# Re-timed first stage of the two-layer GNN kernel: sync-queue bias loads, scalar-engine table step, and the vector engine's tail, one-hot and gather-pacing schedule

A Trainium2 kernel in raw Bass, reviewed for correctness before it was run.

## The reference

~~~python
import numpy as np
import jax
import jax.numpy as jnp
def _softmax(x, axis=-1):
    return jax.nn.softmax(x, axis=axis)
def _gelu(x):
    return jax.nn.gelu(x, approximate=True)
def _silu(x):
    return jax.nn.silu(x)
def _sigmoid(x):
    return jax.nn.sigmoid(x)
def _layernorm(x, axis=-1, eps=1e-05):
    m = jnp.mean(x, axis=axis, keepdims=True)
    v = jnp.var(x, axis=axis, keepdims=True)
    return (x - m) / jnp.sqrt(v + eps)
def _scatter_add(tgt, idx, src, axis=0):
    return tgt.at[idx].add(src)
def _segment_sum(src, seg, n):
    return jax.ops.segment_sum(src, seg, n)
kernel_name = 'mk_gnn_resnorm_d2_gnn_r32_81ebd7'
def setup_inputs(seed: int=0):
    np.random.seed(seed)
    _w = jnp.asarray
    def _rec_inputs():
        import jax
        import jax.numpy as jnp
        _gk = jax.random.key(seed)
        x = -0.0002117 + 1 * jax.random.normal(jax.random.fold_in(_gk, 1), (3125, 256), jnp.float32)
        _s = jax.random.randint(jax.random.fold_in(_gk, 2), (25000,), 0, 3125, jnp.int32)
        _d = jax.random.randint(jax.random.fold_in(_gk, 3), (25000,), 0, 3125, jnp.int32)
        _loop = jnp.arange(3125, dtype=jnp.int32)
        src = jnp.concatenate([_s, _d, _loop])
        dst = jnp.concatenate([_d, _s, _loop])
        _o = jnp.argsort(dst, stable=True)
        src = src[_o]
        dst = dst[_o]
        edge_attr_64 = 0.000279952 + 1.00013 * jax.random.normal(jax.random.fold_in(_gk, 12), (53125, 64), jnp.float32)
        edge_weight = jax.random.uniform(jax.random.fold_in(_gk, 14), (53125,), jnp.float32, 0.0, 0.03125)
        return (x, src, dst, edge_attr_64, edge_weight)
    x, src, dst, edge_attr_64, edge_weight = _rec_inputs()
    def _L0_gnn_setup():
        import jax, jax.numpy as jnp
        import numpy as np
        N_NODES = 3125
        N_EDGES = 100000
        DIM = 256
        LEAKY_SLOPE = 0.2
        EPS = 1e-12
        key = jax.random.key(seed)
        ks = jax.random.split(key, 8)
        embeddings = jax.random.normal(ks[0], (N_NODES, DIM), dtype=jnp.float32)
        edge_src = jax.random.randint(ks[1], (N_EDGES,), 0, N_NODES, dtype=jnp.int32)
        edge_dst = jax.random.randint(ks[2], (N_EDGES,), 0, N_NODES, dtype=jnp.int32)
        edge_val = jax.random.uniform(ks[3], (N_EDGES,), dtype=jnp.float32) / 32.0
        scale = 1.0 / np.sqrt(DIM)
        W1 = jax.random.normal(ks[4], (DIM, DIM), dtype=jnp.float32) * scale
        b1 = jax.random.normal(ks[5], (DIM,), dtype=jnp.float32) * 0.01
        W2 = jax.random.normal(ks[6], (DIM, DIM), dtype=jnp.float32) * scale
        b2 = jax.random.normal(ks[7], (DIM,), dtype=jnp.float32) * 0.01
        return {'embeddings': embeddings, 'edge_src': edge_src, 'edge_dst': edge_dst, 'edge_val': edge_val, 'W1': W1, 'b1': b1, 'W2': W2, 'b2': b2}
    _L0_gnn_all = _L0_gnn_setup()
    _L0_gnn_in = {k: v for k, v in _L0_gnn_all.items() if k in ('W1', 'b1', 'W2', 'b2')}
    del _L0_gnn_all
    def _L1_gnn_setup():
        import jax, jax.numpy as jnp
        import numpy as np
        N = 3125
        E = 10000
        CIN = 256
        EDIM = 64
        EEMB = 256
        H = 1024
        LN_EPS = 1e-05
        def _ln(x, g, b):
            m = jnp.mean(x, axis=-1, keepdims=True)
            v = jnp.var(x, axis=-1, keepdims=True)
            return (x - m) * jax.lax.rsqrt(v + LN_EPS) * g + b
        key = jax.random.key(seed)
        ks = jax.random.split(key, 16)
        def w(k, i, o):
            return (jax.random.normal(k, (i, o), jnp.float32) / np.sqrt(i)).astype(jnp.float32)
        return {'x': jax.random.normal(ks[0], (N, CIN), jnp.float32), 'edge_index': jax.random.randint(ks[1], (2, E), 0, N, dtype=jnp.int64), 'edge_attr': jax.random.normal(ks[2], (E, EDIM), jnp.float32), 'eps': jnp.float32(0.0), 'ee_w1': w(ks[3], EDIM, EEMB), 'ee_b1': jnp.zeros((EEMB,), jnp.float32), 'ee_w2': w(ks[4], EEMB, CIN), 'ee_b2': jnp.zeros((CIN,), jnp.float32), 'w1': w(ks[5], CIN, H), 'b1': jnp.zeros((H,), jnp.float32), 'g1': jnp.ones((H,), jnp.float32), 'be1': jnp.zeros((H,), jnp.float32), 'w2': w(ks[6], H, H), 'b2': jnp.zeros((H,), jnp.float32), 'g2': jnp.ones((H,), jnp.float32), 'be2': jnp.zeros((H,), jnp.float32), 'w3': w(ks[7], H, CIN), 'b3': jnp.zeros((CIN,), jnp.float32), 'bn_g': jnp.ones((CIN,), jnp.float32), 'bn_b': jnp.zeros((CIN,), jnp.float32)}
    _L1_gnn_all = _L1_gnn_setup()
    _L1_gnn_in = {k: v for k, v in _L1_gnn_all.items() if k in ('eps', 'ee_w1', 'ee_b1', 'ee_w2', 'ee_b2', 'w1', 'b1', 'g1', 'be1', 'w2', 'b2', 'g2', 'be2', 'w3', 'b3', 'bn_g', 'bn_b')}
    del _L1_gnn_all
    return {'x': x, 'src': src, 'dst': dst, 'edge_attr_64': edge_attr_64, 'edge_weight': edge_weight, 'L0_gnn_W1': _L0_gnn_in['W1'], 'L0_gnn_b1': _L0_gnn_in['b1'], 'L0_gnn_W2': _L0_gnn_in['W2'], 'L0_gnn_b2': _L0_gnn_in['b2'], 'L1_gnn_eps': _L1_gnn_in['eps'], 'L1_gnn_ee_w1': _L1_gnn_in['ee_w1'], 'L1_gnn_ee_b1': _L1_gnn_in['ee_b1'], 'L1_gnn_ee_w2': _L1_gnn_in['ee_w2'], 'L1_gnn_ee_b2': _L1_gnn_in['ee_b2'], 'L1_gnn_w1': _L1_gnn_in['w1'], 'L1_gnn_b1': _L1_gnn_in['b1'], 'L1_gnn_g1': _L1_gnn_in['g1'], 'L1_gnn_be1': _L1_gnn_in['be1'], 'L1_gnn_w2': _L1_gnn_in['w2'], 'L1_gnn_b2': _L1_gnn_in['b2'], 'L1_gnn_g2': _L1_gnn_in['g2'], 'L1_gnn_be2': _L1_gnn_in['be2'], 'L1_gnn_w3': _L1_gnn_in['w3'], 'L1_gnn_b3': _L1_gnn_in['b3'], 'L1_gnn_bn_g': _L1_gnn_in['bn_g'], 'L1_gnn_bn_b': _L1_gnn_in['bn_b']}
def reference(x, src, dst, edge_attr_64, edge_weight, L0_gnn_W1, L0_gnn_b1, L0_gnn_W2, L0_gnn_b2, L1_gnn_eps, L1_gnn_ee_w1, L1_gnn_ee_b1, L1_gnn_ee_w2, L1_gnn_ee_b2, L1_gnn_w1, L1_gnn_b1, L1_gnn_g1, L1_gnn_be1, L1_gnn_w2, L1_gnn_b2, L1_gnn_g2, L1_gnn_be2, L1_gnn_w3, L1_gnn_b3, L1_gnn_bn_g, L1_gnn_bn_b):
    import jax
    import jax.numpy as jnp
    def _L0_gnn_ref(embeddings, edge_src, edge_dst, edge_val, W1, b1, W2, b2):
        import jax, jax.numpy as jnp
        import numpy as np
        N_NODES = 3125
        N_EDGES = 100000
        DIM = 256
        LEAKY_SLOPE = 0.2
        EPS = 1e-12
        ego_emb = embeddings @ W1.T + b1
        messages = edge_val[:, None] * embeddings[edge_src]
        neighbor_emb = jax.ops.segment_sum(messages, edge_dst, num_segments=embeddings.shape[0])
        interaction_emb = neighbor_emb * embeddings
        side_emb = (neighbor_emb + interaction_emb) @ W2.T + b2
        out = ego_emb + side_emb
        out = jnp.where(out >= 0, out, LEAKY_SLOPE * out)
        norm = jnp.sqrt(jnp.sum(out * out, axis=1, keepdims=True))
        return out / jnp.maximum(norm, EPS)
    def _L1_gnn_ref(x, edge_index, edge_attr, eps, ee_w1, ee_b1, ee_w2, ee_b2, w1, b1, g1, be1, w2, b2, g2, be2, w3, b3, bn_g, bn_b):
        import jax, jax.numpy as jnp
        import numpy as np
        N = 3125
        E = 10000
        CIN = 256
        EDIM = 64
        EEMB = 256
        H = 1024
        LN_EPS = 1e-05
        def _ln(x, g, b):
            m = jnp.mean(x, axis=-1, keepdims=True)
            v = jnp.var(x, axis=-1, keepdims=True)
            return (x - m) * jax.lax.rsqrt(v + LN_EPS) * g + b
        n = x.shape[0]
        sl = jnp.arange(n, dtype=edge_index.dtype)
        ei = jnp.concatenate([edge_index, jnp.stack([sl, sl], axis=0)], axis=1)
        ea = jnp.concatenate([edge_attr, jnp.zeros((n, edge_attr.shape[1]), edge_attr.dtype)], axis=0)
        src, dst = (ei[0], ei[1])
        e = jax.nn.relu(ea @ ee_w1 + ee_b1) @ ee_w2 + ee_b2
        msg = x[src] + e
        agg = jax.ops.segment_sum(msg, dst, num_segments=n)
        h = (1.0 + eps) * x + agg
        h = jax.nn.relu(_ln(h @ w1 + b1, g1, be1))
        h = jax.nn.relu(_ln(h @ w2 + b2, g2, be2))
        y = h @ w3 + b3
        out = x + y
        out = _ln(out, bn_g, bn_b)
        return jax.nn.relu(out)
    edge_index = jnp.stack([src, dst])
    x = _layernorm(x + _L0_gnn_ref(x, src, dst, edge_weight, L0_gnn_W1, L0_gnn_b1, L0_gnn_W2, L0_gnn_b2), axis=-1)
    x = _layernorm(x + _L1_gnn_ref(x, edge_index, edge_attr_64, L1_gnn_eps, L1_gnn_ee_w1, L1_gnn_ee_b1, L1_gnn_ee_w2, L1_gnn_ee_b2, L1_gnn_w1, L1_gnn_b1, L1_gnn_g1, L1_gnn_be1, L1_gnn_w2, L1_gnn_b2, L1_gnn_g2, L1_gnn_be2, L1_gnn_w3, L1_gnn_b3, L1_gnn_bn_g, L1_gnn_bn_b), axis=-1)
    return x
_drawn_inputs = setup_inputs
def setup_inputs(seed=0):
    import zlib
    import numpy as np
    out = dict(_drawn_inputs(seed))
    spreads = {'L1_gnn_ee_b1': (0.0, 0.281),
     'L1_gnn_ee_b2': (0.0, 0.1),
     'L1_gnn_b1': (0.0, 2.0),
     'L1_gnn_g1': (1.0, 0.2),
     'L1_gnn_be1': (0.0, 0.332),
     'L1_gnn_b2': (0.0, 0.1),
     'L1_gnn_g2': (1.0, 0.2),
     'L1_gnn_be2': (0.0, 0.301),
     'L1_gnn_b3': (0.0, 0.1),
     'L1_gnn_bn_g': (1.0, 0.2),
     'L1_gnn_bn_b': (0.0, 0.1)}
    factors = {'edge_weight': 8.0,
     'L0_gnn_b1': 64.0,
     'L0_gnn_W2': 8.0,
     'L0_gnn_b2': 64.0,
     'L0_gnn_W1': 5.928}
    for name, (base, spread) in spreads.items():
        noise = np.random.default_rng([zlib.crc32(name.encode()), seed]).standard_normal(out[name].shape)
        drawn = base * np.exp(spread * noise) if base else spread * noise
        out[name] = jnp.asarray(drawn.astype(out[name].dtype))
    for name, factor in factors.items():
        out[name] = (out[name] * factor).astype(out[name].dtype)
    return out
~~~

## The kernel before

This version passed the check below.

Parts that the change does not touch are left out, as marked.

~~~python
from contextlib import ExitStack
import concourse.bass as bass
from concourse import mybir
F32 = mybir.dt.float32
F32R = mybir.dt.float32r
I32 = mybir.dt.int32
ALU = mybir.AluOpType
ACT = mybir.ActivationFunctionType
AX_X = mybir.AxisListType.X
N, E, D, ED, H = 3125, 53125, 256, 64, 1024
P = 128
BLOCKS = -(-N // P)
TILES = E // N
LAST_ROWS = N - (BLOCKS - 1) * P
LAST_TILES = -(-E // P) - (BLOCKS - 1) * TILES
ROWS_PADDED = BLOCKS * P
EDGES_PADDED = BLOCKS * TILES * P
EDGES = [1, 4]
PAIRS = [(0, 2), (2, 2), (4, 2), (6, 2), (8, 2), (10, 2), (12, 2), (14, 2), (16, 1)]
NP = len(PAIRS)
LAST_PAIRS = LAST_TILES // 2
ABSENT = (BLOCKS - 2) * P
ZERO_ROW = ROWS_PADDED
assert LAST_TILES % 2 == 0
LEAD = 3
AHEAD = 4
ENDING = 3
CHUNKS = [(0, 6), (6, 6), (12, 5)]
KD = D // 128
KH = H // 128
ROWS, LOW = 33, 32
LN_EPS = 1e-5
NORM_EPS = 1e-12
SLOPE = 0.2
SUMS = 10
# ... lines 36 to 39 left out
class Near:
    skewed = True
    def __init__(self, edge):
        self.edge = edge
        self.steps = [(-1, TILES - edge, edge), (0, 0, 4)] + [(0, j, m) for j, m in PAIRS[2:]] + [(1, 0, edge)]
        self.slot = [0]
        for _, _, m in self.steps:
# ... lines 47 to 50 left out
    def row_free(self, p, k):
        if p == 0:
            return 0
        if k < 2:
            return SUMS * (p - 1) + 2
        if PAIRS[k][0] + PAIRS[k][1] <= TILES - self.edge:
            return 0 if p == 1 and k >= LAST_PAIRS else SUMS * (p - 1) + k + 1
        return SUMS if p == 1 else SUMS * p + 1
    def slot_free(self, q, k):
        if isinstance(q, int) and q == 0:
            return 0
        if k < 2:
            return SUMS * (q - 1) + 2
        if PAIRS[k][0] + PAIRS[k][1] <= TILES - self.edge:
            return SUMS * (q - 1) + k + 1
        return SUMS * q + 1
OH_SLOTS = TILES + 2 * EDGES[-1]
OH_GROUPS = [(0, 0), (1, 1), (2, 3), (4, 5), (6, 8), (9, 9)]
# ... lines 69 to 113 left out
def gnn_program(nc, x, xT, src, dst, weight, attrT, w1T, w2T, bias01, bias02, eps_in, ee_w1, ee_b1row, ee_b1,
                ee_w2, ee_b2, m_w1, m_b1, m_g1, m_be1, m_w2, m_b2, m_g2, m_be2, m_w3, m_b3, bn_g, bn_b,
                ident_in, out):
    x1_dram = nc.dram_tensor("x1_dram", (ROWS_PADDED, D), F32).ap()
    hbase_dram = nc.dram_tensor("hbase_dram", (ROWS_PADDED, D), F32).ap()
    table_dram = nc.dram_tensor("table_dram", (ROWS_PADDED + 1, 2 * D), F32).ap()
    with ExitStack() as keep:
        def sb(name, shape, dt, ctx=keep):
            return ctx.enter_context(nc.sbuf_tensor(name, shape, dt))
        def psum(name, shape, ctx):
            return ctx.enter_context(nc.psum_tensor(name, shape, F32))
        def sem(name, ctx=keep):
            return ctx.enter_context(nc.semaphore(name))
# ... lines 127 to 139 left out
        with ExitStack() as ca:
# ... lines 141 to 216 left out
            high = ma("high")
            message = ma("message")
            oh_ready = ma("oh_ready")
            summed = ma("summed")
# ... lines 221 to 234 left out
            DD = 11
            DA = 5
            X_READ, TABLE_MADE, HB_MADE = 4, 10, 11
            N_CONST = 16 * 14
# ... lines 239 to 258 left out
        with ExitStack() as cb:
            def s2(name, shape, dt):
                return sb(name, shape, dt, cb)
            def m2(name):
                return sem(name)
            def place(address):
                assert nc.sbuf_base <= address
                if nc.sbuf_base < address:
# ... lines 267 to 274 left out
            ident_r = s2("ident_r", [P, P], F32R)
            place(raw_base + 8 * 4 * D)
            bias = s2("bias", [P, 2 * H + D], F32)
            w3_high = s2("w3_high", [128, KH, D], F32R)
# ... lines 279 to 283 left out
            bng, bnb = s2("bng", [P, D], F32), s2("bnb", [P, D], F32)
            place(msg_base + 8 * 16 * D)
            w2_high = s2("w2_high", [128, KH, H], F32R)
            source_oh = w2_high[:, 3:5, :].rearrange("p a (j n) -> p (a j) n", n=2 * P)
            place(msg_base + 16 * 16 * D)
            assert nc.sbuf_base + LAST_TILES * 8 * D <= early_end
            grow = s2("grow", [P, TILES, 2 * D], F32R)
# ... lines 291 to 338 left out
            FIRST_Z, LATE_Z = 5, 6
            AHEAD_GROUPS = 3
            SPLIT_SUM = 3
            LATE = 1
            LATE_SUM = 6
            LAST_SUM = SUMS - 1
            LN = 5
            FIN = 11
# ... lines 347 to 350 left out
            N_SPLIT = len(pieces)
            HALVES = 2 * N_SPLIT
# ... lines 353 to 358 left out
            LAST = BLOCKS - 1
# ... lines 360 to 379 left out
        def _(sp):
# ... lines 381 to 436 left out
            def store_hb(b, par):
                wait(sp, hb_stored, 16 * b)
                sp.nop(nofuse=True)
                after(sp, dd_of, b, HB_MADE)
                sp.nop(nofuse=True)
                sp.dma_start(rows(hbase_dram, b), hb[par][:, :]).then_inc(hb_stored, 16)
# ... lines 443 to 449 left out
            def second_stage():
# ... lines 451 to 458 left out
                def store(p, b):
# ... lines 460 to 463 left out
                    else:
                        sp.dma_start(rows(out, b), res[:, :]).then_inc(out_stored, 16)
                def load_bias(layer):
                    source, width = ((m_b1, H), (m_b2, H), (m_b3, D))[layer]
                    sp.dma_start(bias[:, layer * H:layer * H + width], source).then_inc(bias_in[layer], 16)
# ... lines 469 to 476 left out
                    if exists(i - 1):
                        load_x1(i - 1, block_at(i - 1))
                    if exists(i - 2):
                        store(i - 2, block_at(i - 2))
                def near():
                    enter()
                    for i in range(3):
                        iteration(i)
                    with sp.Fori(3, BLOCKS - 1) as i:
                        iteration(i)
                    sp.wait_ge(h_ready, BLOCKS)
                    sp.nop(nofuse=True)
                    sp.dma_start(hbx[:, :], rows(x1_dram, block_at(LAST))).then_inc(x1_last_in, 16)
                    load_x1(LAST - 1, block_at(LAST - 1))
                    for p in range(LAST - 2, BLOCKS):
                        store(p, block_at(p))
                def general():
                    for layer in range(3):
                        load_bias(layer)
                    enter()
                    def general_block(b):
                        load_hb(b, b)
                        load_x1(b, b)
                        store(b, b)
                    general_block(0)
                    with sp.Fori(1, BLOCKS - 1) as b:
                        general_block(b)
                    general_block(BLOCKS - 1)
                return load_bias, near, general
            load_bias, second_near, second_general = second_stage()
            with sp.If(lvl > 0):
                load_xs(0)
                load_xT(0)
                sp.wait_ge(zero_made, 1)
                for b in range(BLOCKS - 2, BLOCKS):
                    sp.dma_start(rows(table_dram, b), s_r[:, :]).then_inc(zero_stored, 16)
                sp.dma_start(table_dram[ZERO_ROW:ZERO_ROW + 1, :], s_r[0:1, :]).then_inc(zero_stored, 16)
                for c in range(3):
                    load_near_attr(1, c)
                weights = [(load_w2, k) for k in range(KH)] + [(load_w1, k) for k in range(KD)]
                weights += [(load_w3, k) for k in range(2)]
                for b in range(1, BLOCKS - 1):
                    load_near_attr(b + 1, 0)
                    load_xs(b)
                    load_near_attr(b + 1, 1)
                    load_xr(b - 1)
                    if not is_last(b + 1):
                        load_near_attr(b + 1, 2)
                    load_xT(b)
                    if exists(b - 2):
                        store(b - 2, b % 2)
                    if 3 <= b < 3 + len(weights):
                        load, k = weights[b - 3]
                        load(k)
                load_xs(BLOCKS - 1)
                load_xr(BLOCKS - 2)
                load_xT(BLOCKS - 1)
                store_table(BLOCKS - 3, 0)
                load_xr(BLOCKS - 1)
                sp.wait_ge(message, NP * (BLOCKS - 1))
                for layer in range(3):
                    load_bias(layer)
                store_hb(BLOCKS - 3, 0)
                store_table(BLOCKS - 2, 1)
                put_table(BLOCKS - 1, 0)
                store_hb(BLOCKS - 2, 1)
                store_hb(BLOCKS - 1, 0)
                second_near()
            with sp.Else():
                sp.wait_ge(prep, 3)
                sp.dma_start(table_dram[ZERO_ROW:ZERO_ROW + 1, :].rearrange("r (k n) -> (r k) n", n=P),
                             zero_oh[0:2 * D // P, :]).then_inc(zero_stored, 16)
                for c in range(3):
                    sp.wait_ge(attr_in[c], 16)
                for k in range(KH):
                    load_w2(k)
                for k in range(KD):
                    load_w1(k)
                for k in range(2):
                    load_w3(k)
                def general_block(b):
                    load_xs(b)
                    load_xT(b)
                    load_xr(b)
                    with sp.Fori(0, BLOCKS) as n:
                        for c in range(3):
                            sp.wait_ge(message, NP * (b * BLOCKS + n) + 3 * c + 3)
                            load_attr(n, c)
                    store(b, 0)
                general_block(0)
                with sp.Fori(1, BLOCKS) as b:
                    general_block(b)
                second_general()
            sp.wait_ge(out_stored, 16 * BLOCKS)
        @block.gpsimd
        def _(pool):
            pool.iota(lane[:, :], [[1, 3 * P]], base=-P, channel_multiplier=0,
                      allow_small_or_imprecise_dtypes=True).then_inc(pool_ready, 1)
            pool.iota(base[:, :], [[P, BLOCKS], [0, TILES]], base=0, channel_multiplier=0,
                      allow_small_or_imprecise_dtypes=True).then_inc(pool_ready, 1)
            pool.wait_ge(src_in, 16)
            def stage_idx(n, c):
                j0, m = CHUNKS[c]
                pool.tensor_copy(idx[c][:, :], src_all[:, tile_cols(n, j0, m)]).then_inc(idx_ready[c], 1)
            def gather_chunk(q, c):
                j0, m = CHUNKS[c]
                pool.wait_ge(idx_ready[c], q + 1)
                pool.nop(nofuse=True)
                for j in range(j0, j0 + m):
                    if j % 2 == 0:
                        pool.wait_ge(message, NP * q + j // 2 + 1)
                        pool.nop(nofuse=True)
                    pool.indirect_dma_start(
                        out=raw[:, j, :], out_offset=None, in_=x,
                        in_offset=bass.IndirectOffsetOnAxis(ap=idx[c][:, j - j0:j - j0 + 1], axis=0),
                    ).then_inc(gathered[j], 16)
# ... lines 593 to 600 left out
            def near_gathers(q):
                for j in range(LAST_TILES if is_last(q) else TILES):
                    if j % 2 == 0:
                        pool.wait_ge(message, NP * (q - 1) + j // 2 + 1)
                        pool.nop(nofuse=True)
                    pool.indirect_dma_start(
# ... lines 607 to 615 left out
            def general_program():
                for j in range(TILES):
                    pool.wait_ge(gathered[j], 16)
                def general_block(b):
                    with pool.Fori(0, BLOCKS) as n:
                        q = b * BLOCKS + n
                        for c in range(3):
                            pool.wait_ge(message, NP * q + 3 * c + 3)
                            stage_idx(n, c)
                            gather_chunk(q, c)
# ... lines 626 to 717 left out
        def _(pe):
# ... lines 719 to 725 left out
            def edge_layer(q, k, start=0):
                j0, m = PAIRS[k]
                pe.wait_ge(attr_in[k // 3], 16 * (q + 1 + (1 if start else 0)))
                wait(pe, message, start + NP * q + k - 2)
                for j in range(j0, j0 + m):
                    mm = pe.matmul(ps_e[k % 3][:, (j - j0) * D:(j - j0 + 1) * D],
# ... lines 732 to 738 left out
            def near_step(path, b, c, bank):
# ... lines 740 to 744 left out
                if 2 <= c <= NP - 1:
                    pe.wait_ge(message, NP * b + c + 1)
                elif c == 1:
                    pe.wait_ge(message, NP * b + 2)
                elif c == SUMS - 1:
                    pe.wait_ge(message, NP * (b + 1) + (path.edge + 1) // 2)
                for j in range(j0, j0 + m):
                    mm = add_tile(bank, j, path.slot[c] + j - j0, c == first and j == j0,
# ... lines 753 to 760 left out
            def products(b, part):
# ... lines 762 to 778 left out
                else:
                    if k == 0 and edge_bank(b) is ps_w:
                        after(pe, dd_of, b - 1, HB_MADE)
                    elif k == 0:
                        pe.wait_ge(message, NP * (BLOCKS - 1) + b - (BLOCKS - 3) + 1)
                    if k == 0:
                        pe.matmul(edge_bank(b)[:, 0:D], ones0[:, :], bias1[:, :], start=True, stop=False)
# ... lines 786 to 831 left out
            def general_program():
# ... lines 833 to 836 left out
                def general_block(b):
# ... lines 838 to 842 left out
                    with pe.Fori(0, BLOCKS) as n:
                        q = b * BLOCKS + n
                        for k, (j0, m) in enumerate(PAIRS):
                            edge_layer(q, k, NP)
                            pe.wait_ge(oh_ready, NP * q + k + 1)
                            pe.wait_ge(message, NP * (q + 1) + k + 1)
                            for j in range(j0, j0 + m):
                                mm = add_tile(0, j, j, False, False)
# ... lines 851 to 857 left out
            def second_stage():
# ... lines 859 to 1098 left out
                def general_program():
# ... lines 1100 to 1103 left out
                    def general_block(b):
# ... lines 1105 to 1109 left out
                        with pe.Fori(0, BLOCKS) as n:
                            q = b * BLOCKS + n
                            for k, (j0, m) in enumerate(PAIRS):
                                pe.wait_ge(oh2_ready, NP * q + k + 1)
                                for j in range(j0, j0 + m):
# ... lines 1115 to 1138 left out
                second_general()
            choose(pe, lvl, near_stages, general_stages)
        @block.scalar
        def _(act):
            act.wait_ge(prep, 2)
            act.activation(warm[:, :], ln_eps[:, :], ACT.Sqrt)
            act.wait_ge(weight_in, 16)
            act.wait_ge(level_ready, 1)
            lvl = act.value_load(level[0:1, 0:1])
            def weight_highs(first, end):
                for whole, high_part, _ in pieces[first:end]:
                    act.activation(high_part, whole, ACT.Copy).then_inc(w_high, 1)
            def highs(path, q, n, k):
                j0, m = PAIRS[k]
                wait(act, summed, path.slot_free(q, k))
                for j in range(j0, j0 + m):
                    act.wait_ge(gathered[j], 16 * (q + (2 if path is General else 1)))
                    act.activation(msg[:, j, 0, 0:D], raw[:, j, :], ACT.Copy,
                                   scale=w_sb[:, tile_cols(n, j)])
                act.wait_ge(edge_net, NP * q + k + 1)
                act.activation(msg[:, j0:j0 + m, 0, D:2 * D],
                               ps_e[k % 3][:, 0:m * D].rearrange("p (j d) -> p j d", d=D),
                               ACT.Relu).then_inc(high, 1)
            def turned(b):
                act.wait_ge(s_turned, b + 1)
                wait(act, edge_dense, b)
                act.activation(sT[:, :], ps_t[:, 0:4 * P], ACT.Copy).then_inc(sT_ready, 1)
            def leak(b):
                act.wait_ge(dense, b + 1)
                after(act, dd_of, b - 1, 1)
                act.activation(ol[:, :], ps_d[:, 0:D], ACT.Copy, scale=SLOPE).then_inc(da_of(b)[0], 1)
            def norm(b):
                made, at = da_of(b)
                after(act, dd_of, b, 1)
                act.activation(sq[:, :], o[:, :], ACT.Square, accum_out=st[:, 0:1]).then_inc(made, 1)
                act.wait_ge(made, at + 2)
                act.activation(st[:, 1:2], st[:, 0:1], ACT.Sqrt).then_inc(made, 1)
            def deviation(b):
                after(act, dd_of, b, 6)
                act.activation(st[:, 5:6], st[:, 4:5], ACT.Sqrt, bias=ln_eps[:, :]).then_inc(da_of(b)[0], 1)
            def table_high(b, par):
                after(act, dd_of, b, 9)
                act.activation(table[par][:, 0, :], tb[:, :], ACT.Copy).then_inc(da_of(b)[0], 1)
            def near_block(path, b, par):
                for s in range(NP):
                    q, k = (b, s + LEAD) if s + LEAD < NP else (b + 1, s + LEAD - NP)
                    if has_pair(q, k) and not (is_last(q) and k >= LEAD - 1):
                        highs(path, q, q, k)
                    if exists(b - 2) and s == 0:
                        norm(b - 2)
                    if exists(b - 1) and s == 3:
                        turned(b - 1)
                    if exists(b - 2) and s == 4:
                        deviation(b - 2)
                    if exists(b - 2) and s == 5:
                        table_high(b - 2, par)
                    if exists(b - 1) and s == 7:
                        leak(b - 1)
            def near_program(path):
                for k in range(LEAD):
                    highs(path, 0, 0, k)
                for b in range(BLOCKS - 2):
                    near_block(path, b, b % 2)
                before, last = BLOCKS - 2, BLOCKS - 1
                near_block(path, before, 1)
                norm(before - 1)
                highs(path, last, last, 2)
                turned(before)
                deviation(before - 1)
                highs(path, last, last, 3)
                table_high(before - 1, 0)
                leak(before)
                norm(before)
                act.wait_ge(w_in, 16 * (KD + KH + 2))
                act.wait_ge(edge_net, NP * last + LAST_PAIRS)
                turned(last)
                deviation(before)
                leak(last)
                table_high(before, 1)
                norm(last)
                weight_highs(0, 1)
                deviation(last)
                weight_highs(1, 2)
                table_high(last, 0)
                act.wait_ge(counted, 1)
                act.activation(counts, ps_sum[1][:, 0:2 * P], ACT.Copy).then_inc(counts_copied, 1)
                weight_highs(2, 6)
            def general_program():
                def general_block(b):
                    with act.Fori(0, BLOCKS) as n:
                        for k in range(NP):
                            highs(General, b * BLOCKS + n, n, k)
                    turned(b)
                    leak(b)
                    norm(b)
                    deviation(b)
                    table_high(b, 0)
                general_block(0)
                with act.Fori(1, BLOCKS) as b:
                    general_block(b)
            def second_stage():
                def enter():
                    for layer in range(3):
                        act.wait_ge(bias_in[layer], 16)
                    act.wait_ge(banks_written, 1)
                    act.wait_ge(consts2, 96)
                def open_z(layer, b, n):
                    wait(act, zn_ready[layer][n], b)
                    at = layer * H + n * 512
# ... lines 1248 to 1435 left out
        def _(dve):
# ... lines 1437 to 1469 left out
            def constants():
# ... lines 1471 to 1489 left out
                dve.wait_ge(prep, n_prep + 13)
            def near_oh(path, b, c, half=None):
                if c not in near_sum_steps(b):
                    return
# ... lines 1494 to 1507 left out
            def low_edge(k):
                j0, m = PAIRS[k]
                dve.scalar_tensor_tensor(msg[:, j0:j0 + m, 1, D:2 * D],
                                         ps_e[k % 3][:, 0:m * D].rearrange("p (j d) -> p j d", d=D), 0.0,
                                         msg[:, j0:j0 + m, 0, D:2 * D].bitcast(F32), ALU.max, ALU.subtract)\
                   .then_inc(message, 1)
            def take_s(b, steps, bank):
                dve.wait_ge(summed, steps)
                dve.wait_ge(xs_in, 16 * (b + 1))
                wait(dve, s_turned, b)
                dve.scalar_tensor_tensor(s_r[:, 0:D], xs[:, :], 1.0, ps_sum[bank][:, 0:D], ALU.add, ALU.mult)
                dve.tensor_tensor(s_r[:, D:2 * D], ps_sum[bank][:, D:2 * D], r0[:, :], ALU.add).then_inc(s_ready, 1)
            def tail(b, n, par, lag=1):
                made, at = dd_of(b)
                act_made, act_at = da_of(b)
                if n == 1:
                    dve.wait_ge(dense, b + 1)
                    dve.wait_ge(act_made, act_at + 1)
                    ins = dve.tensor_tensor(o[:, :], ps_d[:, 0:D], ol[:, :], ALU.max)
                elif n == 2:
                    dve.wait_ge(act_made, act_at + 3)
                    ins = dve.tensor_scalar(st[:, 2:3], st[:, 1:2], NORM_EPS, None, ALU.max)
                elif n == 3:
                    dve.wait_ge(made, at + 2)
                    ins = dve.reciprocal(st[:, 3:4], st[:, 2:3])
                elif n == X_READ:
                    dve.wait_ge(made, at + 3)
                    dve.wait_ge(xr_in, 16 * (b + 1))
                    ins = dve.scalar_tensor_tensor(y[:, :], o[:, :], st[:, 3:4], xr[:, :], ALU.mult, ALU.add)
                elif n == 5:
                    dve.wait_ge(made, at + 4)
                    ins = dve.bn_stats(bn6[:, :], y[:, :])
                elif n == 6:
                    dve.wait_ge(made, at + 5)
                    dve.nop(nofuse=True)
                    ins = dve.bn_aggr(st[:, 3:5], bn6[:, :])
                elif n == 7:
                    dve.wait_ge(act_made, act_at + 4)
                    ins = dve.reciprocal(st[:, 6:7], st[:, 5:6])
                elif n == 8:
                    dve.wait_ge(made, at + 7)
                    wait(dve, x1_stored, 16 * (b - lag))
                    wait(dve, table_stored, 16 * (b - lag))
                    ins = dve.tensor_scalar(x1[par][:, :], y[:, :], st[:, 3:4], st[:, 6:7], ALU.subtract, ALU.mult)
                elif n == 9:
                    dve.wait_ge(made, at + 8)
                    ins = dve.tensor_tensor(tb[:, :], x1[par][:, :], eb2[:, :], ALU.add)
                elif n == TABLE_MADE:
                    dve.wait_ge(act_made, act_at + DA)
                    ins = dve.tensor_tensor(table[par][:, 1, :], tb[:, :], table[par][:, 0, :].bitcast(F32),
                                            ALU.subtract)
                else:
                    dve.wait_ge(made, at + 8)
                    dve.wait_ge(edge_dense, b + 1)
                    wait(dve, hb_stored, 16 * (b - lag))
                    ins = dve.scalar_tensor_tensor(hb[par][:, :], x1[par][:, :], eps_t[:, :], edge_bank(b)[:, 0:D],
                                                   ALU.mult, ALU.add)
                ins.then_inc(made, 1)
            TAIL_1 = {(8, 1): 1}
            TAIL_2 = {(1, 1): 2, (1, 2): 3, (2, 0): 4, (3, 1): 5, (3, 2): 6, (4, 1): 7, (4, 2): 8, (4, 3): 9,
                      (6, 0): 10, (7, 1): 11}
            def follow(q, k):
                tiles = TILES * q + PAIRS[k][0] + PAIRS[k][1] + AHEAD
                if not isinstance(q, int) or tiles <= TILES * (BLOCKS - 1) + LAST_TILES:
                    dve.wait_ge(issued, tiles)
            def near_block(path, b, bank, places=range(NP)):
                def fill(s, place):
                    if exists(b - 1) and (s, place) in TAIL_1:
                        tail(b - 1, TAIL_1[s, place], 1 - bank)
                    if exists(b - 2) and (s, place) in TAIL_2:
                        tail(b - 2, TAIL_2[s, place], bank)
                for s in places:
                    q, k = (b, s + LEAD) if s + LEAD < NP else (b + 1, s + LEAD - NP)
                    j0, m = PAIRS[k]
                    if has_pair(q, k):
                        follow(q, k)
                    if s <= 5:
                        near_oh(path, b, s + 3)
                    if s == 5:
                        near_oh(path, b, SUMS - 1)
                    if s >= 6 and exists(b + 1):
                        if s == 6:
                            near_oh(path, b + 1, 0)
                        if s <= 7:
                            near_oh(path, b + 1, 1, s - 6)
                        else:
                            near_oh(path, b + 1, 2)
                    if has_pair(q, k):
                        dve.wait_ge(high, NP * q + k + 1)
                        for j in range(j0, j0 + m):
                            low_neighbour(q, j)
                    fill(s, 0)
                    if has_pair(q, k):
                        low_edge(k)
                    for place in range(1, 4):
                        fill(s, place)
                    if s == 1 and exists(b - 1):
                        take_s(b - 1, SUMS * b, 1 - bank)
            def near_program(path):
                dve.memset(s_r[:, :], 0.0).then_inc(zero_made, 1)
                for k in range(LEAD):
                    dve.wait_ge(high, k + 1)
                    for j in range(PAIRS[k][0], PAIRS[k][0] + PAIRS[k][1]):
                        low_neighbour(0, j)
                    low_edge(k)
                near_oh(path, 0, 1)
                near_oh(path, 0, 2)
                near_block(path, 0, 0)
                constants()
                dve.wait_ge(zero_stored, 48)
                for b in range(1, BLOCKS - 2):
                    near_block(path, b, b % 2)
                before, last = BLOCKS - 2, BLOCKS - 1
                near_block(path, before, 1, range(NP - 1))
                def messages(k):
                    dve.wait_ge(high, NP * last + k + 1)
                    low_neighbour(last, 2 * k)
                    low_neighbour(last, 2 * k + 1)
                    low_edge(k)
                def tails(b, first, end):
                    for n in range(first, end):
                        tail(b, n, b % 2)
                tails(before - 1, 1, 2)
                take_s(before, SUMS * last, 1)
                tails(before - 1, 2, 7)
                near_oh(path, last, 2)
                near_oh(path, last, 3)
                messages(2)
                tails(before - 1, 7, 10)
                messages(3)
                tails(before - 1, 10, 11)
                tails(before, 1, 2)
                take_s(last, SUMS * BLOCKS, 0)
                dve.tensor_copy(ident_r[:, :], ident[:, :]).then_inc(prep2, 3)
                tails(before, 2, 7)
                tails(before - 1, 11, DD + 1)
                tails(before, 7, 10)
                tails(last, 1, 2)
                tails(before, 10, 11)
                tails(last, 2, 7)
                tails(before, 11, DD + 1)
                tails(last, 7, DD + 1)
            def general_program():
                constants()
                dve.memset(bad[0:1, 0:1, 0:1, 0:1], 0.0).then_inc(message, NP)
                def general_block(b):
                    with dve.Fori(0, BLOCKS) as n:
                        q = b * BLOCKS + n
                        for k, (j0, m) in enumerate(PAIRS):
                            dve.wait_ge(summed, NP * q + k + 1)
                            equal(dve, oh[:, j0:j0 + m, :], lane[:, P:2 * P], dst2[:, tile_cols(n, j0, m)], m)\
                                .then_inc(oh_ready, 1)
                            dve.wait_ge(high, NP * q + k + 1)
                            for j in range(j0, j0 + m):
                                low_neighbour(n, j)
                            low_edge(k)
                    dve.wait_ge(oh_ready, NP * BLOCKS * (b + 1))
                    dve.tensor_scalar(dst_f[:, :, :], dst_f[:, :, :], float(-P), None, ALU.add)\
                       .then_inc(rel_ready, 1)
                    dve.wait_ge(rel_ready, b + 1)
                    take_s(b, NP * BLOCKS * (b + 1) + NP, 0)
                    for n in range(1, DD + 1):
                        tail(b, n, 0, 0)
                general_block(0)
                with dve.Fori(1, BLOCKS) as b:
                    general_block(b)
            def second_stage():
                def enter():
                    dve.memset(zero2[:, :], 0.0).then_inc(prep2, 1)
# ... lines 1677 to 1689 left out
                dst2 = dst_f[:, :, :].rearrange("p b j -> p (b j)")
                def near_oh(path, p, group):
                    steps = [c for c in range(OH_GROUPS[group][0], OH_GROUPS[group][1] + 1) if c in sum_steps_at(p)]
                    if not steps:
# ... lines 1694 to 1799 left out
                def iteration(path, i):
                    if exists(i - 2):
                        finish1(i - 2)
                    if exists(i + 1) and exists(i):
                        for group in range(AHEAD_GROUPS, len(OH_GROUPS)):
                            near_oh(path, i + 1, group)
                    if exists(i):
                        h_low(i)
# ... lines 1808 to 1825 left out
                    if exists(i + 2):
                        near_oh(path, i + 2, 0)
                    split(1, i - 1, 1)
                    split(0, i, 0)
                    if exists(i + 2):
                        near_oh(path, i + 2, 1)
                    split(0, i, 1)
                    if exists(i + 2):
                        near_oh(path, i + 2, 2)
                    if exists(i + 1):
                        take_h(i + 1, SUMS * (i + 2), i + 1)
                def late_iteration(path, i):
                    for group in range(3):
                        near_oh(path, i + 1, group)
                    h_low(i)
                    near_oh(path, i + 1, 3)
                    stats(1, i - 1, 0)
                    stats(1, i - 1, 1)
# ... lines 1844 to 1851 left out
                    for group in range(4, len(OH_GROUPS)):
                        near_oh(path, i + 1, group)
                    split(1, i - 1, 0)
                    split(1, i - 1, 1)
# ... lines 1856 to 1861 left out
                    for group in range(AHEAD_GROUPS):
                        near_oh(path, i + 2, group)
                def scalars(layer, b):
                    aggregate(mv[layer][:, 0:2], bs[layer][:, :, :], ln[layer], LN * b + 2)
# ... lines 1866 to 1899 left out
                def first_block(path):
# ... lines 1901 to 1909 left out
                    normalize(0, 0)
                    near_oh(path, 1, 0)
                    near_oh(path, 1, 1)
                    weight_lows_from_copies(14, 15)
                    split(0, 0, 0)
                    split(0, 0, 1)
                    weight_lows_from_copies(15, LAYER_2)
                    for group in range(2, len(OH_GROUPS)):
                        near_oh(path, 1, group)
                    weight_lows_from_copies(LAYER_2, HALVES)
                    dve.wait_ge(consts2, 96)
# ... lines 1921 to 1929 left out
                def general_program():
# ... lines 1931 to 1935 left out
                    def general_block(b):
                        with dve.Fori(0, BLOCKS) as n:
                            q = b * BLOCKS + n
                            for k, (j0, m) in enumerate(PAIRS):
                                dve.wait_ge(sum_done, NP * q + k + 1)
                                equal(dve, oh[:, j0:j0 + m, :], lane[:, P:2 * P], dst2[:, tile_cols(n, j0, m)], m)\
# ... lines 1942 to 1971 left out
def build_arrays(inputs):
    import numpy as np
    a = {k: np.asarray(v) for k, v in inputs.items()}
    def col(v, fill):
        padded = np.full(EDGES_PADDED, fill, v.dtype)
        padded[:E] = v
        return np.ascontiguousarray(padded.reshape(BLOCKS * TILES, P).T)
# ... lines 1979 to 2002 left out
def kernel(**inputs):
# ... lines 2004 to 2007 left out
    for name, a in build_arrays(inputs).items():
        arrays[f"in_{name}"] = a
        args.append(nc.dram_tensor(f"in_{name}", a.shape, mybir.dt.from_np(a.dtype), kind="ExternalInput").ap())
    args.append(nc.dram_tensor("out", (N, D), F32, kind="ExternalOutput").ap())
# ... lines 2012 to 2014 left out
~~~

## The change

The change rebalances the first stage so that the vector engine delivers edge messages earlier and the per-block normalisation tail fills later gaps. The one-hot tiles of a block's first sum step and several tail steps move to other places in the step loop, and the scalar engine's table step moves with them. The three bias loads are issued earlier, once the raw tiles they overlay are free. The block whose loop stops one step short gets its last tail step explicitly.

~~~diff
--- before.py
+++ after.py
@@ -527,16 +527,16 @@
                         store(b - 2, b % 2)
                     if 3 <= b < 3 + len(weights):
                         load, k = weights[b - 3]
                         load(k)
+                sp.wait_ge(message, NP * (BLOCKS - 1))
+                for layer in range(3):
+                    load_bias(layer)
                 load_xs(BLOCKS - 1)
                 load_xr(BLOCKS - 2)
                 load_xT(BLOCKS - 1)
                 store_table(BLOCKS - 3, 0)
                 load_xr(BLOCKS - 1)
-                sp.wait_ge(message, NP * (BLOCKS - 1))
-                for layer in range(3):
-                    load_bias(layer)
                 store_hb(BLOCKS - 3, 0)
                 store_table(BLOCKS - 2, 1)
                 put_table(BLOCKS - 1, 0)
                 store_hb(BLOCKS - 2, 1)
@@ -1189,9 +1189,9 @@
                     if exists(b - 1) and s == 3:
                         turned(b - 1)
                     if exists(b - 2) and s == 4:
                         deviation(b - 2)
-                    if exists(b - 2) and s == 5:
+                    if exists(b - 2) and s == 7:
                         table_high(b - 2, par)
                     if exists(b - 1) and s == 7:
                         leak(b - 1)
             def near_program(path):
@@ -1563,12 +1563,12 @@
                     ins = dve.scalar_tensor_tensor(hb[par][:, :], x1[par][:, :], eps_t[:, :], edge_bank(b)[:, 0:D],
                                                    ALU.mult, ALU.add)
                 ins.then_inc(made, 1)
             TAIL_1 = {(8, 1): 1}
-            TAIL_2 = {(1, 1): 2, (1, 2): 3, (2, 0): 4, (3, 1): 5, (3, 2): 6, (4, 1): 7, (4, 2): 8, (4, 3): 9,
-                      (6, 0): 10, (7, 1): 11}
+            TAIL_2 = {(0, 1): 2, (0, 2): 3, (2, 1): 4, (3, 1): 5, (3, 2): 6, (4, 1): 7, (4, 2): 8, (6, 1): 9,
+                      (7, 1): 10, (8, 2): 11}
             def follow(q, k):
-                tiles = TILES * q + PAIRS[k][0] + PAIRS[k][1] + AHEAD
+                tiles = TILES * q + PAIRS[k][0] + 2 + AHEAD
                 if not isinstance(q, int) or tiles <= TILES * (BLOCKS - 1) + LAST_TILES:
                     dve.wait_ge(issued, tiles)
             def near_block(path, b, bank, places=range(NP)):
                 def fill(s, place):
@@ -1585,23 +1585,22 @@
                         near_oh(path, b, s + 3)
                     if s == 5:
                         near_oh(path, b, SUMS - 1)
                     if s >= 6 and exists(b + 1):
-                        if s == 6:
-                            near_oh(path, b + 1, 0)
                         if s <= 7:
                             near_oh(path, b + 1, 1, s - 6)
                         else:
                             near_oh(path, b + 1, 2)
                     if has_pair(q, k):
                         dve.wait_ge(high, NP * q + k + 1)
                         for j in range(j0, j0 + m):
                             low_neighbour(q, j)
-                    fill(s, 0)
                     if has_pair(q, k):
                         low_edge(k)
-                    for place in range(1, 4):
+                    for place in range(1, 3):
                         fill(s, place)
+                    if s == 7 and exists(b + 1):
+                        near_oh(path, b + 1, 0)
                     if s == 1 and exists(b - 1):
                         take_s(b - 1, SUMS * b, 1 - bank)
             def near_program(path):
                 dve.memset(s_r[:, :], 0.0).then_inc(zero_made, 1)
@@ -1618,8 +1617,9 @@
                 for b in range(1, BLOCKS - 2):
                     near_block(path, b, b % 2)
                 before, last = BLOCKS - 2, BLOCKS - 1
                 near_block(path, before, 1, range(NP - 1))
+                tail(before - 2, HB_MADE, 1)
                 def messages(k):
                     dve.wait_ge(high, NP * last + k + 1)
                     low_neighbour(last, 2 * k)
                     low_neighbour(last, 2 * k + 1)
~~~

## The check

The check is the build for the chip, then a run in the instruction-level simulator with its race detector on. The run must end, and the outputs must be finite and agree with the reference within bounds. The ways it can end:

A. it passes
B. a data race: two accesses to the same memory (SBUF, PSUM or DRAM) that nothing orders, a PSUM bank conflict among them
C. a semaphore race: a wait that different increments can meet, or an increment or clear that is not ordered with a wait and can change what the wait sees
D. deadlock or hang: instructions wait on each other for ever, whether the build finds the cycle, the simulator stops, or the run times out
E. NaN or inf turns up in an output or on the way
F. wrong values: finite, but they differ from the reference by more than the check allows
G. a read of memory that was never written or still holds another tile's data, or an access out of bounds
H. the build refuses the kernel: no space, an operand or instruction that the hardware rules do not allow, or a check of the builder such as low-precision accumulation
I. the chip stops the program with an error

## The review, before the run

**One-hot order (least trusted).** The old order of `near_oh` calls was strictly 0, 1, 2, …, 9 in each block. Step 0 of block b+1 came at s=6, step 1 in halves at s=6 and s=7, and step 2 at s=8.

The new order is step 1 half 0 (s=6), step 1 half 1 (s=7), the messages and tail of s=7, then `near_oh(path, b + 1, 0)`, then step 2.

The only one-hot semaphore visible for this stage is the single counter `oh_ready`. The PE must run step 0 first, because `slot_free` returns `SUMS * q + 1` for the edge tiles. If `near_step` waits for a count that grows with c, the increment for step 1 now satisfies the wait for step 0.

No other visible wait covers that read:
- Step 0 has no message wait; the visible branches cover only c=1, c=2..8 and c=9.
- The PE's preceding step 9 waits for message (b+1, 0) with edge 1, or (b+1, 1) with edge 4. Both precede the moved write.
- `HB_MADE` of b-2 now follows the write, but at b=0 no such block exists.

At block 1 the PE could therefore read step-0 slots that are still to be written, and block 0 has no step 0 to fill them earlier. The PE side is unchanged. This is safe only if the hidden wait for step 0 already covers step 1's count, and no visible line shows that.

**Tail counts.** The new `TAIL_2` keeps steps 2 to 11 in order and uses only places 1 and 2, which `range(1, 3)` covers. At s=8, `tail(b-1, 1)` now precedes `tail(b-2, 11)`. The ending already interleaves neighbouring blocks this way, so `dd_of` must separate neighbouring blocks. Same-parity order holds: block b-2 reaches 11 before block b starts. Block 23 runs `range(NP - 1)` and skips s=8; `tail(before - 2, HB_MADE, 1)` supplies block 21's eleventh increment with the right parity.

**HB_MADE and the PE.** `products` waits for `HB_MADE` of the previous block before overwriting `ps_w`. That step now sits behind message (b+1, 2) and behind `tail(b-1, 1)`, which needs `dense` and `leak`. A cycle appears only if the PE runs the edge product before the dense product or before `edge_layer(b+1, 2)`. `turned` waiting on `edge_dense` suggests that dense comes first. The placement is hidden, so some hang risk remains.

**ACT.** `table_high` at s=7 waits for tail 9 at (6,1). Tail 10 at (7,1) waits for `table_high`, which ACT reaches after the highs that the DVE has already consumed. It precedes `leak(b-1)`, so the order of `da_of` increments holds. `norm` at s=0 feeds tail 2 at (0,1) with no cycle.

**SP order.** The bias wait is 9·24 = 216 messages, reached at s=5 of block 23. Nothing needed for it is loaded after the new position: xs(22), xr(21) and attr(23) are all issued in the loop. `bias` is 2304 floats, exactly raw tiles 8 to 16. The last block uses tiles 0 to 7, so the overlay is free once block 23's messages are done. `store(21)` waits for the added tail, which does not depend on any later SP work.

**`follow`.** Only k=8 changes, from 17q+21 to 17q+22. The extra gather is tile (q+1, 4), which waits for message 9q+3, already past. For q=23 the value is 413, within 416.

**Buffers.** `o` is read by tail 4 at (2,1), before the next tail 1 at (8,1). `tb` is not rewritten before tail 10. `x1`, `table` and `hb` keep their store waits.

**Numerics, shapes and space.** No operand, dtype or allocation changes.

The schedule looks tuned, and a hidden joint wait would make it pass. Without one, the reordered one-hot write is unordered with the PE's read.

A 0.36, B 0.42, C 0.03, D 0.08, E 0.03, F 0.03, G 0.04, H 0.005, I 0.005

Forecast: B

## The result

The version failed with a data race.

~~~text
RaceCondition: Single-core race (core 0)
READ(oh) without proper synchronization with prior op WRITE(oh) which is DVE instruction #73, but this READ is only synchronized with DVE instructions through #69.
Prior Instruction I-22796 : DVE TensorScalarPtr wait:S[summed]>=1 out=[dt.float32r@oh_set:[[3200, 128], [1, 128]]] in=[dt.float32@lane_set+256:[[384, 128], [1, 128]], dt.float32@rel_set+16:[[425, 128], [1, 1]]] op0=AluOpType.is_equal reverse0=False op1=AluOpType.bypass reverse1=False apply_transpose=False is_tensor_scalar_addr=False is_scalar_tensor_tensor=False is_tensor_tensor_scan=False negate_second_output=False  update:S[oh_ready]++1
Current Instruction I-9350 :  PE Matmult wait:S[oh_ready]>=11 out=[dt.float32@ps_sum1_set:[[512, 128], [1, 512]]] in=[dt.float32r@msg_set+16384:[[17408, 128], [1, 512]], dt.float32r@oh_set:[[3200, 128], [1, 128]]] start_tensor_calc=True stop_tensor_calc=False tile_size=(128, 128) tile_position=(0, 0) 
~~~

## The repair

A later version passed the same check. Against the failing version:

~~~diff
--- before.py
+++ after.py
@@ -1557,21 +1557,21 @@
                     ins = dve.tensor_tensor(table[par][:, 1, :], tb[:, :], table[par][:, 0, :].bitcast(F32),
                                             ALU.subtract)
                 else:
                     dve.wait_ge(made, at + 8)
                     dve.wait_ge(edge_dense, b + 1)
                     wait(dve, hb_stored, 16 * (b - lag))
                     ins = dve.scalar_tensor_tensor(hb[par][:, :], x1[par][:, :], eps_t[:, :], edge_bank(b)[:, 0:D],
                                                    ALU.mult, ALU.add)
                 ins.then_inc(made, 1)
-            TAIL_1 = {(8, 1): 1}
+            TAIL_1 = {(8, 2): 1}
             TAIL_2 = {(0, 1): 2, (0, 2): 3, (2, 1): 4, (3, 1): 5, (3, 2): 6, (4, 1): 7, (4, 2): 8, (6, 1): 9,
-                      (7, 1): 10, (8, 2): 11}
+                      (7, 1): 10, (8, 1): 11}
             def follow(q, k):
                 tiles = TILES * q + PAIRS[k][0] + 2 + AHEAD
                 if not isinstance(q, int) or tiles <= TILES * (BLOCKS - 1) + LAST_TILES:
                     dve.wait_ge(issued, tiles)
             def near_block(path, b, bank, places=range(NP)):
                 def fill(s, place):
                     if exists(b - 1) and (s, place) in TAIL_1:
                         tail(b - 1, TAIL_1[s, place], 1 - bank)
                     if exists(b - 2) and (s, place) in TAIL_2:
@@ -1592,19 +1592,19 @@
                             near_oh(path, b + 1, 2)
                     if has_pair(q, k):
                         dve.wait_ge(high, NP * q + k + 1)
                         for j in range(j0, j0 + m):
                             low_neighbour(q, j)
                     if has_pair(q, k):
                         low_edge(k)
                     for place in range(1, 3):
                         fill(s, place)
-                    if s == 7 and exists(b + 1):
+                    if s == 6 and exists(b + 1):
                         near_oh(path, b + 1, 0)
                     if s == 1 and exists(b - 1):
                         take_s(b - 1, SUMS * b, 1 - bank)
             def near_program(path):
                 dve.memset(s_r[:, :], 0.0).then_inc(zero_made, 1)
                 for k in range(LEAD):
                     dve.wait_ge(high, k + 1)
                     for j in range(PAIRS[k][0], PAIRS[k][0] + PAIRS[k][1]):
                         low_neighbour(0, j)
~~~

## Which parts matter

Each of these was run through the same check:

- only the part of the repair at lines 1566 to 1568 (from `TAIL_1 = {(8, 1): 1}`) of the failing version: failed with a data race, as before
- only the part of the repair at lines 1601 to 1601 (from `if s == 7 and exists(b + 1):`) of the failing version: failed with a data race ("PsumBankConflict: PSUM bank conflict (core 0): PE WRITE(ps_w) and the earlier DVE READ(ps_w) both use PSUM bank 7, partitions 0-31, and nothing orders them: the earlier instruction is DVE instruction #198 and engine PE is only synchronized with DVE instructions through #197. Two engines may not access one 2048-byte PSUM bank within the same 32-partition quadrant at the same time, reads included and whether or not their bytes overlap (here partitions 0-127 on DVE and 0-127 on PE): the bank is one single-ported RAM per partition and the hardware does not a")

## Why

**The fault.** As far as the evidence shows, both defects have the same shape: one counter, a wait that names a position in it, and producers whose order was changed.

**One-hot tiles.** The failing version moved `near_oh(path, b + 1, 0)` from the head of the s=6 work to the end of s=7. It now follows both halves of step 1, `near_oh(path, b + 1, 1, s - 6)`. The PE side is unchanged.

The reported read starts an accumulation in `ps_sum1`. It takes `msg_set+16384` with a row of 17408, which is 17 tiles of 1024, so this is tile 16. It also takes the slot at the start of `oh`. That is step 0 of block 1 on the edge-1 path: `(-1, TILES - edge, edge)` gives tile 16 of the previous block.

The read waits for `oh_ready` ≥ 11, which has the form SUMS·1 + 0 + 1. The tool says this wait orders it only after DVE #69, while the write is #73.

The gap can be counted in block 0 at s=7, where k=1:
- #69 is the end of step 1's second half.
- #70 and #71 are two `low_neighbour` calls, if each is one instruction (its body is left out).
- #72 is `low_edge`.
- There is no tail work, because b-2 and the s=8 entry do not apply.
- #73 is step 0.

So step 1's increment supplied the count that step 0 used to supply, and PE may read slot 0 before it is written.

**Tail steps.** At s=8 the failing version runs `tail(b-1, 1)` at place 1 and `tail(b-2, 11)` at place 2. In the old table, 11 stood at (7, 1), before it.

With only the one-hot line repaired, PE's write of `ps_w` is ordered through DVE #197, but the `ps_w` read is #198. Adjacent numbers fit these two adjacent fills: #197 is tail 1, and #198 is tail 11, which reads `edge_bank(b)`.

The wait involved is probably `after(pe, dd_of, b - 1, HB_MADE)`. If neighbouring blocks share one counter with DD = 11 increments per block, tail 1 of the next block brings it to the value meant for tail 11. The body of `dd_of` is left out, so the shared counter is inferred. Separate counters per parity would not let tail 1 meet that wait.

**The repair.** `if s == 6 and exists(b + 1):` puts step 0 after step 1's first half but before its second. That this passes fits an increment on the second half only, so step 0 again supplies the count PE waits for.

Exchanging `TAIL_1 = {(8, 2): 1}` and `(8, 1): 11` makes tail 11 of the older block precede tail 1 of the newer, so `HB_MADE` again means that the read is done. Both are real cures, as far as the shown code tells: the increments again come in the order the waits appear to assume.

Each part alone still fails: the tail swap alone with the one-hot race, the one-hot move alone with the `ps_w` conflict. Together they pass.

The earlier bias loads, the move of `table_high` to s=7, the `follow` change and the explicit `tail(before - 2, HB_MADE, 1)` all remain in the passing version, so with the repair none of them fails this check.

**Not settled.** The left-out lines of `near_oh` and `near_step` hide the exact increments and waits. They also hide what makes up for block 0 having no step 0. Whether later blocks race on `oh` too was not run.

## On a chip

Probably harmful: nothing in the shown code stops PE from reading a one-hot slot four DVE instructions too early, which would give wrong neighbour sums, though no chip run shows it. For the second fault, the Trainium skill's page "PSUM — Partial Sum Buffer" says that two engines on one bank and quadrant at once raise `PSUM_COLLISION` and that colliding reads return wrong data. Whether the two accesses would really overlap in time is not shown.

## The review in hindsight

The forecast and the main cause were right. The deciding step was to list the old and new order of the `near_oh` calls against the one counter and find that "the increment for step 1 now satisfies the wait for step 0". The review even placed the exposure at block 1, where the tool reported it.

The second race was missed. The review saw that "`tail(b-1, 1)` now precedes `tail(b-2, 11)`" and closed the point with "The ending already interleaves neighbouring blocks this way, so `dd_of` must separate neighbouring blocks". That carried a property of the ending over to the steady loop.

The ending is not evidence for the loop. The constant `ENDING = 3` and the special branch of `products` for `b - (BLOCKS - 3)` suggest that the last three blocks are treated apart. The old tables had put `(7, 1): 11` of `TAIL_2` before `(8, 1): 1` of `TAIL_1`, so in the loop they never interleaved the tails of two blocks.

A test with one counter would have shown the risk: with 11 increments per block, swapping the last of one block with the first of the next leaves the totals equal and changes which instruction a wait stands for.

In the paragraph on `HB_MADE` the review then looked only for a hang, not for an early release.

## What to carry to other kernels

When a schedule change moves producers that increment one counting semaphore, write out the old and new order of increments and check that every wait's number still names the instruction it protects; equal totals do not prove that. Do this for each counter the change reorders, since one such fault can hide another, as the runs of single repair parts showed. Do not take a prologue's or an ending's interleaving as proof that the steady loop may interleave the same way.
